# Expert padding moved ahead of the dispatched rows, with a wider tile table and the last block's scale-and-shift moved to VectorE

A Trainium2 kernel in raw Bass, reviewed for correctness before it was run.

## The reference

~~~python
import numpy as np
import jax
import jax.numpy as jnp
def _softmax(x, axis=-1):
    return jax.nn.softmax(x, axis=axis)
def _gelu(x):
    return jax.nn.gelu(x, approximate=True)
def _silu(x):
    return jax.nn.silu(x)
def _sigmoid(x):
    return jax.nn.sigmoid(x)
def _layernorm(x, axis=-1, eps=1e-05):
    m = jnp.mean(x, axis=axis, keepdims=True)
    v = jnp.var(x, axis=axis, keepdims=True)
    return (x - m) / jnp.sqrt(v + eps)
def _scatter_add(tgt, idx, src, axis=0):
    return tgt.at[idx].add(src)
def _segment_sum(src, seg, n):
    return jax.ops.segment_sum(src, seg, n)
kernel_name = 'mk_adaln_d1_jaxref_r8_c24b73'
def setup_inputs(seed: int=0):
    np.random.seed(seed)
    _w = jnp.asarray
    def _L0_attn_setup():
        import jax, jax.numpy as jnp
        import numpy as np
        B, S, D, H = (2, 256, 256, 16)
        HD = D // H
        key = jax.random.key(seed)
        kx, kq, kk, kv, ko = jax.random.split(key, 5)
        scale = 1.0 / np.sqrt(D)
        return {'x': jax.random.normal(kx, (B, S, D), dtype=jnp.float32), 'wq': jax.random.normal(kq, (D, D), dtype=jnp.float32) * scale, 'wk': jax.random.normal(kk, (D, D), dtype=jnp.float32) * scale, 'wv': jax.random.normal(kv, (D, D), dtype=jnp.float32) * scale, 'wo': jax.random.normal(ko, (D, D), dtype=jnp.float32) * scale}
    _L0_attn_in = _L0_attn_setup()
    def _L0_ffn_setup():
        import jax, jax.numpy as jnp
        import numpy as np
        HIDDEN = 256
        NUM_EXPERTS = 32
        TOP_K = 4
        D_MOE = 96
        D_SHARED = 512
        B, S = (1, 256)
        def _moe_forward(hidden_states, gate_w, gate_up_proj, down_proj, shared_gate_w, shared_up_w, shared_down_w, shared_expert_gate_w):
            Bb, Ss, d = hidden_states.shape
            x = hidden_states.reshape(-1, d)
            T = x.shape[0]
            router_logits = x @ gate_w.T
            routing_weights = jax.nn.softmax(router_logits.astype(jnp.float32), axis=-1)
            topk_w, topk_idx = jax.lax.top_k(routing_weights, TOP_K)
            topk_w = topk_w / (jnp.sum(topk_w, axis=-1, keepdims=True) + 1e-20)
            topk_w = topk_w.astype(x.dtype)
            comb = jnp.zeros((T, NUM_EXPERTS), x.dtype).at[jnp.arange(T)[:, None], topk_idx].add(topk_w)
            sh = jax.nn.silu(x @ shared_gate_w.T) * (x @ shared_up_w.T)
            shared_out = sh @ shared_down_w.T
            shared_gate = jax.nn.sigmoid(x @ shared_expert_gate_w.T)
            out0 = shared_gate * shared_out
            def body(acc, inp):
                gu_w, dn_w, w_e = inp
                gu = x @ gu_w.T
                gate, up = (gu[:, :D_MOE], gu[:, D_MOE:])
                h = jax.nn.silu(gate) * up
                y = h @ dn_w.T
                return (acc + w_e[:, None] * y, None)
            out, _ = jax.lax.scan(body, out0, (gate_up_proj, down_proj, comb.T))
            return out.reshape(Bb, Ss, d)
        key = jax.random.key(seed)
        ks = jax.random.split(key, 8)
        sc = 0.02
        return {'hidden_states': jax.random.normal(ks[0], (B, S, HIDDEN), jnp.float32), 'gate_w': jax.random.normal(ks[1], (NUM_EXPERTS, HIDDEN), jnp.float32) * sc, 'gate_up_proj': jax.random.normal(ks[2], (NUM_EXPERTS, 2 * D_MOE, HIDDEN), jnp.float32) * sc, 'down_proj': jax.random.normal(ks[3], (NUM_EXPERTS, HIDDEN, D_MOE), jnp.float32) * sc, 'shared_gate_w': jax.random.normal(ks[4], (D_SHARED, HIDDEN), jnp.float32) * sc, 'shared_up_w': jax.random.normal(ks[5], (D_SHARED, HIDDEN), jnp.float32) * sc, 'shared_down_w': jax.random.normal(ks[6], (HIDDEN, D_SHARED), jnp.float32) * sc, 'shared_expert_gate_w': jax.random.normal(ks[7], (1, HIDDEN), jnp.float32) * sc}
    _L0_ffn_in = _L0_ffn_setup()
    _L0_c = _w((lambda *s: np.random.randn(*s).astype(np.float32) * 0.05)(4, 256))
    _L0_wmod = _w((lambda *s: np.random.randn(*s).astype(np.float32) * 0.05)(256, 6 * 256) * 256 ** (-0.5))
    _d = {'L0_attn_x': _L0_attn_in['x'], 'L0_attn_wq': _L0_attn_in['wq'], 'L0_attn_wk': _L0_attn_in['wk'], 'L0_attn_wv': _L0_attn_in['wv'], 'L0_attn_wo': _L0_attn_in['wo'], 'L0_ffn_gate_w': _L0_ffn_in['gate_w'], 'L0_ffn_gate_up_proj': _L0_ffn_in['gate_up_proj'], 'L0_ffn_down_proj': _L0_ffn_in['down_proj'], 'L0_ffn_shared_gate_w': _L0_ffn_in['shared_gate_w'], 'L0_ffn_shared_up_w': _L0_ffn_in['shared_up_w'], 'L0_ffn_shared_down_w': _L0_ffn_in['shared_down_w'], 'L0_ffn_shared_expert_gate_w': _L0_ffn_in['shared_expert_gate_w'], 'L0_c': _L0_c, 'L0_wmod': _L0_wmod}
    _x0 = _d['L0_attn_x']
    _d['L0_attn_x'] = jax.random.normal(jax.random.fold_in(jax.random.key(seed), 1), (4, 512, 256), dtype=_x0.dtype)
    del _x0
    return _d
def reference(L0_attn_x, L0_attn_wq, L0_attn_wk, L0_attn_wv, L0_attn_wo, L0_ffn_gate_w, L0_ffn_gate_up_proj, L0_ffn_down_proj, L0_ffn_shared_gate_w, L0_ffn_shared_up_w, L0_ffn_shared_down_w, L0_ffn_shared_expert_gate_w, L0_c, L0_wmod):
    def _L0_attn_ref(x, wq, wk, wv, wo):
        import jax, jax.numpy as jnp
        import numpy as np
        B, S, D, H = (2, 256, 256, 16)
        HD = D // H
        bsz, seqlen, dim = x.shape
        xq = (x @ wq.T).reshape(bsz, seqlen, H, HD)
        xk = (x @ wk.T).reshape(bsz, seqlen, H, HD)
        xv = (x @ wv.T).reshape(bsz, seqlen, H, HD)
        scores = jnp.einsum('bqhd,bkhd->bhqk', xq, xk)
        probs = jax.nn.softmax(scores.astype(jnp.float32), axis=-1).astype(xq.dtype)
        out = jnp.einsum('bhqk,bkhd->bqhd', probs, xv).reshape(bsz, seqlen, dim)
        return out @ wo.T
    def _L0_ffn_ref(hidden_states, gate_w, gate_up_proj, down_proj, shared_gate_w, shared_up_w, shared_down_w, shared_expert_gate_w):
        import jax, jax.numpy as jnp
        import numpy as np
        HIDDEN = 256
        NUM_EXPERTS = 32
        TOP_K = 4
        D_MOE = 96
        D_SHARED = 512
        B, S = (1, 256)
        def _moe_forward(hidden_states, gate_w, gate_up_proj, down_proj, shared_gate_w, shared_up_w, shared_down_w, shared_expert_gate_w):
            Bb, Ss, d = hidden_states.shape
            x = hidden_states.reshape(-1, d)
            T = x.shape[0]
            router_logits = x @ gate_w.T
            routing_weights = jax.nn.softmax(router_logits.astype(jnp.float32), axis=-1)
            topk_w, topk_idx = jax.lax.top_k(routing_weights, TOP_K)
            topk_w = topk_w / (jnp.sum(topk_w, axis=-1, keepdims=True) + 1e-20)
            topk_w = topk_w.astype(x.dtype)
            comb = jnp.zeros((T, NUM_EXPERTS), x.dtype).at[jnp.arange(T)[:, None], topk_idx].add(topk_w)
            sh = jax.nn.silu(x @ shared_gate_w.T) * (x @ shared_up_w.T)
            shared_out = sh @ shared_down_w.T
            shared_gate = jax.nn.sigmoid(x @ shared_expert_gate_w.T)
            out0 = shared_gate * shared_out
            def body(acc, inp):
                gu_w, dn_w, w_e = inp
                gu = x @ gu_w.T
                gate, up = (gu[:, :D_MOE], gu[:, D_MOE:])
                h = jax.nn.silu(gate) * up
                y = h @ dn_w.T
                return (acc + w_e[:, None] * y, None)
            out, _ = jax.lax.scan(body, out0, (gate_up_proj, down_proj, comb.T))
            return out.reshape(Bb, Ss, d)
        return _moe_forward(hidden_states, gate_w, gate_up_proj, down_proj, shared_gate_w, shared_up_w, shared_down_w, shared_expert_gate_w)
    x = L0_attn_x
    mod = (_silu(L0_c) @ L0_wmod).reshape(L0_c.shape[0], 6, 1, -1)
    sa, ca, ga, sb, cb, gb = (mod[:, 0], mod[:, 1], mod[:, 2], mod[:, 3], mod[:, 4], mod[:, 5])
    ga = (2 * (ga >= 0) - 1) * jnp.maximum(jnp.abs(ga), 0.25)
    gb = (2 * (gb >= 0) - 1) * jnp.maximum(jnp.abs(gb), 0.25)
    h = _layernorm(x, axis=-1) * (1 + ca) + sa
    x = x + ga * _L0_attn_ref(h, L0_attn_wq, L0_attn_wk, L0_attn_wv, L0_attn_wo)
    h = _layernorm(x, axis=-1) * (1 + cb) + sb
    x = x + gb * _L0_ffn_ref(h, L0_ffn_gate_w, L0_ffn_gate_up_proj, L0_ffn_down_proj, L0_ffn_shared_gate_w, L0_ffn_shared_up_w, L0_ffn_shared_down_w, L0_ffn_shared_expert_gate_w)
    return x
_drawn_inputs = setup_inputs
def setup_inputs(seed=0):
    import zlib
    import numpy as np
    out = dict(_drawn_inputs(seed))
    spreads = {}
    factors = {'L0_ffn_gate_w': 8.0,
     'L0_ffn_gate_up_proj': 8.0,
     'L0_ffn_down_proj': 8.0,
     'L0_ffn_shared_gate_w': 8.0,
     'L0_ffn_shared_up_w': 8.0,
     'L0_ffn_shared_down_w': 8.0,
     'L0_ffn_shared_expert_gate_w': 8.0}
    for name, (base, spread) in spreads.items():
        noise = np.random.default_rng([zlib.crc32(name.encode()), seed]).standard_normal(out[name].shape)
        drawn = base * np.exp(spread * noise) if base else spread * noise
        out[name] = jnp.asarray(drawn.astype(out[name].dtype))
    for name, factor in factors.items():
        out[name] = (out[name] * factor).astype(out[name].dtype)
    return out
~~~

## The kernel before

This version passed the check below.

Parts that the change does not touch are left out, as marked.

~~~python
from contextlib import ExitStack
import concourse.bass as bass
from concourse import mybir
ALU = mybir.AluOpType
ACT = mybir.ActivationFunctionType
AXX = mybir.AxisListType.X
F32 = mybir.dt.float32
F32R = mybir.dt.float32r
I32 = mybir.dt.int32
U32 = mybir.dt.uint32
P = 128
B, S, D = 4, 512, 256
H, HD = 16, 16
KD = D // P
TJ = S // P
NT = B * TJ
G = 4
NG = H // G
E, TOPK, DM, DS = 32, 4, 96, 512
CAP = B * S + P
MT = B * S * TOPK // P + E
ROW = D + 2
SKIP = 1 << 20
NY = B * S * TOPK
EPS = 1e-5
XP = 8
YP = 4
CR = 8
DVE_STEPS = 31
POOL_STEPS = 43
class Steps:
    def __init__(self, eng, sem):
        self.eng, self.sem, self.base, self.n = eng, sem, 0, 0
    def did(self, ins):
        ins.then_inc(self.sem, 1)
        self.n += 1
    def wait(self):
        self.eng.wait_ge(self.sem, self.base + self.n)
    def then(self, ins):
        self.did(ins)
        self.wait()
    def enter(self, i, per):
# ... lines 43 to 46 left out
class Turn:
    ORDER = (
# ... lines 49 to 54 left out
        ("MAX3", "pre"), ("SG3", "post"), ("OUT2", "att"), ("SU3", "post"), ("MOD6", "mod"), ("SD0", "post"), ("MOD7", "mod"), ("SD1", "post"))
    def __init__(self, b, kinds, before, loop_from=None):
        self.b, self.kinds = b, kinds
        self.att, self.pre, self.post, self.mod, self.end = (kind in kinds for kind in ("att", "pre", "post", "mod", "end"))
# ... lines 59 to 67 left out
def adaln_moe_kernel(nc, x_in, wq, wk, wv, wo, gate, up, down, sgate, sup, sdown, c_in, wmod_in, out):
    ctx = ExitStack()
    with ctx:
        def sb(name, shape, dt=F32):
            return ctx.enter_context(nc.sbuf_tensor(name, shape, dt))
        def sem(name):
            return ctx.enter_context(nc.semaphore(name))
        def overlay(first, second):
            made, ends = [], []
            for specs in (first, second):
                with ExitStack() as here:
                    for name, shape, dt in specs:
                        made.append(here.enter_context(nc.sbuf_tensor(name, shape, dt)))
                    ends.append(nc.sbuf_base)
            sb(f"{first[0][0]}_{second[0][0]}", [P, max(ends) - nc.sbuf_base], mybir.dt.uint8)
            return made
        q_stack, k_stack, probs, up_sb, down_sb = overlay(
            [("q_stack", [P, H, S], F32R), ("k_stack", [P, H, S], F32R), ("probs", [P, 2 * G, S], F32)],
            [("up_sb", [P, KD * E * 2 * DM], F32), ("down_sb", [DM, E * D], F32)])
        comb = up_sb[:, 0:CR * TOPK * D].rearrange("p (r n) -> p r n", r=CR)
        wmod, c_rep, wo_sb, h2, sh_tanh, onehot, picked, lgT, ex, rank, chosen = overlay(
            [("wmod", [P, KD, 6 * D], F32), ("c_rep", [P, KD, B, P], F32), ("wo_sb", [P, KD, D], F32)],
            [("h2", [P, TJ, ROW], F32), ("sh_tanh", [P, 2, S], F32), ("onehot", [P, TJ * TOPK, E], F32),
             ("picked", [P, TJ * TOPK, E], F32), ("lgT", [E + 1, S], F32), ("ex", [P, TJ, E + TOPK], F32),
             ("rank", [P, TJ, E], F32), ("chosen", [P, TJ, E], F32)])
        qk_hi, sh_hidT = overlay([("qk_hi", [P, 4, S], F32R)], [("sh_hidT", [P, 4, S], F32)])
        xn, qk_lo = overlay([("xn", [P, TJ, D], F32)], [("qk_lo", [P, 4, S], F32R)])
        y_sb = qk_lo[:, :, :].bitcast(F32).rearrange("p c (h d) -> p (c h) d", h=2)
        o_norm, e_hid, e_hidT = overlay(
            [("o_norm", [P, TJ, D], F32)], [("e_hid", [P, 2, 2 * DM], F32), ("e_hidT", [DM, 2, 2 * P], F32)])
        v_ext, v_new, hT, oT_raw, max_hi, max_lo, xe, e_silu, tabf, tab, cnt, past, past_n = overlay(
            [("v_ext", [P, TJ, H, 32], F32), ("v_new", [P, TJ, H, HD], F32), ("hT", [P, KD, S], F32),
             ("oT_raw", [P, S], F32), ("max_hi", [G, S], F32R), ("max_lo", [G, S], F32R)],
            [("xe", [P, 2 * XP, ROW], F32), ("e_silu", [P, 2, 2 * DM], F32), ("tabf", [1, 2 * P], F32), ("tab", [1, P], I32), ("cnt", [P, E], F32),
             ("past", [P, E], F32), ("past_n", [P, E], F32)])
        oT = sb("oT", [P, KD, S])
        h2T = oT
        xeT = oT
        x = sb("x", [P, NT * D])
        wq_sb, wk_sb, wv_sb = (sb(n, [P, KD, D]) for n in ("wq_sb", "wk_sb", "wv_sb"))
        wo_g = sb("wo_g", [P, B * KD * D])
        mod_b = sb("mod_b", [P, B * 3 * D])
        gate_sb = sb("gate_sb", [P, KD, E + 1])
        sgate_sb, sup_sb = (sb(n, [P, KD, DS]) for n in ("sgate_sb", "sup_sb"))
# ... lines 112 to 116 left out
        gtmp = sb("gtmp", [P, 2, D])
        pad_rows = sb("pad_rows", [P, ROW])
        bn = sb("bn", [P, NT, 6])
        mv = sb("mv", [P, NT, 2])
# ... lines 121 to 128 left out
        rsum = sb("rsum", [P, TJ, G])
        iota_e, base_i = sb("iota_e", [P, E], I32), sb("base_i", [P, E], I32)
        iota_ef, base_f = sb("iota_ef", [P, E]), sb("base_f", [P, E])
        thr_i, thr_f = sb("thr_i", [P, NT], I32), sb("thr_f", [P, NT])
        tile_i, tile_f = sb("tile_i", [P, 1], I32), sb("tile_f", [P, 1])
        home = sb("home", [P, NT * TOPK], I32)
        lg = sb("lg", [P, TJ, E + 1])
        v8 = sb("v8", [P, TJ, 8])
        i8 = sb("i8", [P, TJ, 8], U32)
        z4, s4, sgt = (sb(n, [P, TJ]) for n in ("z4", "s4", "sgt"))
        p4, w4, e4 = (sb(n, [P, TJ, TOPK]) for n in ("p4", "w4", "e4"))
        sg = sb("sg", [P, NT])
        before = sb("before", [P, TJ + 1, E])
        slot_f = sb("slot_f", [P, TJ * TOPK])
        slot_i = sb("slot_i", [P, TJ * TOPK], I32)
        ntile, ctile = sb("ntile", [P, E]), sb("ctile", [P, E])
        tcol = sb("tcol", [P, 4])
        tcol2 = sb("tcol2", [P, 2])
        pad_at = sb("pad_at", [P, E // 2], I32)
        ps = ctx.enter_context(nc.psum_tensor("ps", [P, 8, 512], F32))
        scr = nc.dram_tensor("qk_scratch", [B * 8, P, S], F32, kind="Internal").ap()
        xs = nc.dram_tensor("dispatched", [E * CAP + P, ROW], F32, kind="Internal").ap()
        yk = nc.dram_tensor("results", [NY, D], F32, kind="Internal").ap()
        mod_ld, w_ld, sh_ld, up_ld = sem("mod_ld"), sem("w_ld"), sem("sh_ld"), sem("up_ld")
        x_ld = [sem(f"x_ld{i}") for i in range(B)]
        pool_s, dve_s, consts = sem("pool_s"), sem("dve_s"), sem("consts")
        c_exp, c_rep_s, stats, rstd_s, nmr_s, modT_ps, modT_s = (
            sem(n) for n in ("c_exp", "c_rep_s", "stats", "rstd_s", "nmr_s", "modT_ps", "modT_s"))
# ... lines 157 to 162 left out
        st_full, exp_done, pv_done, o_free, v_in_place = (
            sem(n) for n in ("st_full", "exp_done", "pv_done", "o_free", "v_in_place"))
        stats2, rstd2_s, tanh_s = sem("stats2"), sem("rstd2_s"), sem("tanh_s")
        h2_ready, ex_in, ex_out, chosen_s, slots_s = (
            sem(n) for n in ("h2_ready", "ex_in", "ex_out", "chosen_s", "slots_s"))
        h2_norm, top_s, weights_s = sem("h2_norm"), sem("top_s"), sem("weights_s")
        disp = [sem(f"disp{j}") for j in range(TJ)]
# ... lines 170 to 177 left out
        SC, ST, O, MISC = (0, 1), (2, 3, 4), 5, (6, 7)
# ... lines 179 to 185 left out
        last = Turn(B - 1, {"att", "post"}, [at_loop[m] + (LOOP1 - LOOP0) * per_turn[m] for m in range(2)])
        drain = Turn(B, {"post", "end"}, [last.base[m] + last.count[m] for m in range(2)])
        all_uses = [drain.base[m] + drain.count[m] for m in range(2)]
        PAIRS = MT // 2
        def apart(eng):
            eng.sem_inc(passed, 1)
        def full(eng, t, name):
            m, n = t.use(name)
            eng.wait_ge(misc_full[m], n + 1)
            return ps[:, MISC[m], :]
        def frees(ins, t, name):
            ins.then_inc(misc_free[t.use(name)[0]], 1)
        def own_free(eng, t, name):
            m, n = t.use(name)
            eng.wait_ge(misc_free[m], n + 1)
        def above(eng, sem_, value):
            if not isinstance(value, int) or value > 0:
                eng.wait_ge(sem_, value)
        def pad(eng, lo, hi):
            eng.wait_ge(tab_s, 1)
            if lo == 0:
                eng.dma_start(xs[E * CAP:E * CAP + P, :], pad_rows[:, :]).then_inc(pad_s, 16)
            with eng.Fori(lo, hi, 1) as i:
                word = eng.value_load(pad_at[0:1, bass.ds(i, 1)], min_val=0, max_val=(1 << 24) - 1)
                for half, n in ((0, word & 4095), (1, word >> 12)):
                    at = nc.s_assert_within(n, 0, B * S) + (2 * CAP * i + half * CAP)
                    eng.dma_start(xs[bass.ds(at, P), :], pad_rows[:, :]).then_inc(pad_s, 16)
        block = ctx.enter_context(nc.Block())
        @block.sync
        def _(sp):
            sp.dma_start(cT[:, :].rearrange("p (k b) -> p k b", k=KD), c_in.rearrange("(k p) b -> p k b", p=P)).then_inc(mod_ld, 16)
            sp.dma_start(wmod[:, :, :], wmod_in.rearrange("(k p) n -> p k n", p=P)).then_inc(mod_ld, 16)
            for w_d, w_s in ((wq, wq_sb), (wk, wk_sb), (wv, wv_sb), (wo, wo_sb), (gate, gate_sb)):
                sp.dma_start(w_s[:, :, :], w_d.rearrange("(k p) n -> p k n", p=P)).then_inc(w_ld, 16)
            for w_d, w_s in ((sgate, sgate_sb), (sup, sup_sb), (sdown, sdown_sb)):
                sp.dma_start(w_s[:, :, :], w_d.rearrange("(k p) n -> p k n", p=P)).then_inc(sh_ld, 16)
            def spill_half(t, half):
# ... lines 223 to 226 left out
                for comp, src in ((0, qk_hi), (1, qk_lo)):
                    sp.dma_start(scr[bass.ds(8 * (t.b + 1) + 4 * half + 2 * comp, 2), :, :].rearrange("q p n -> p q n"),
                                 src[:, 2 * half:2 * half + 2, :].bitcast(F32)).then_inc(spill[half], 16)
            def load_group(b, g):
# ... lines 231 to 239 left out
            def max_rows(t, g):
                sp.wait_ge(consts, 3)
                m, n = t.use(f"MAX{g}")
                sp.wait_ge(misc_free[m], n + 1)
# ... lines 244 to 261 left out
                spill_half(lead, half)
                load_group(0, 2 * half)
                if half == 0:
                    load_group(0, 1)
            max_rows(lead, 3)
            turn(first)
            with sp.Fori(LOOP0, LOOP1, 1) as b:
                turn(middle(b))
            turn(last)
            sp.wait_ge(pv_done, 4 * NG * B)
            sp.wait_ge(h2_ready, B)
            for k in range(KD):
                sp.dma_start(up_sb[:, k * E * 2 * DM:(k + 1) * E * 2 * DM],
                             up[k * P:(k + 1) * P, :]).then_inc(up_ld, 16)
            sp.dma_start(down_sb[:, :], down).then_inc(up_ld, 16)
            pad(sp, 0, E // 4)
            sp.wait_ge(pad_s, 16 * (E + 1))
            for j in range(TJ):
                sp.wait_ge(disp[j], 16 * B * TOPK)
            def load_pair(q, r):
                word = sp.value_load(tab[0:1, bass.ds(P // 2 + q, 1)], min_val=0, max_val=(1 << 20) - 1)
                for half, place in ((0, word & 1023), (1, word >> 10)):
                    at = nc.s_assert_within(place, 0, E * CAP // P) * P
                    sp.dma_start(xe[:, 2 * r + half, :], xs[bass.ds(at, P), :]).then_inc(xe_ld[r], 16)
            for r in range(XP):
                load_pair(r, r)
            with sp.Fori(1, PAIRS // XP, 1) as i:
                for r in range(XP):
                    sp.wait_ge(y_out[r % YP], 32 * (XP // YP * (i - 1) + r // YP + 1))
                    apart(sp)
                    load_pair(XP * i + r, r)
            for r in range(YP):
                sp.wait_ge(y_out[r], 32 * (PAIRS // YP))
# ... lines 295 to 297 left out
                sp.dma_start(comb[:, t % CR, :], yk[t * P * TOPK:(t + 1) * P * TOPK, :].rearrange(
                    "(p k) d -> p (k d)", k=TOPK)).then_inc(comb_ld[t % CR], 16)
        @block.gpsimd
        def _(pool):
            st = Steps(pool, pool_s)
            st.did(pool.memset(ident[:, :], 0.0))
            st.did(pool.memset(ones[:, :], 1.0))
            st.did(pool.memset(upper[:, :], 1.0))
            st.did(pool.iota(iota_e[:, :], pattern=[[1, E]], base=0, channel_multiplier=0))
            st.did(pool.iota(base_i[:, :], pattern=[[CAP, E]], base=0, channel_multiplier=0))
            st.did(pool.iota(thr_i[:, :], pattern=[[P, NT]], base=0, channel_multiplier=0))
            st.did(pool.iota(tile_i[:, :], pattern=[[0, 1]], base=0, channel_multiplier=1))
            st.did(pool.iota(home[:, :], pattern=[[P * TOPK, NT], [1, TOPK]], base=0, channel_multiplier=TOPK))
            st.did(pool.memset(mhalf[:, :], -0.5))
            st.did(pool.memset(pad_rows[:, :], 0.0))
            st.did(pool.memset(before[:, TJ, :], 0.0))
            st.wait()
            st.did(pool.affine_select(out=ident[:, :], in_=ident[:, :], compare_op=ALU.not_equal, fill=1.0, base=0,
                                      pattern=[[-1, P]], channel_multiplier=1))
            st.did(pool.affine_select(out=upper[:, :], in_=upper[:, :], compare_op=ALU.is_gt, fill=0.0, base=0,
                                      pattern=[[1, P]], channel_multiplier=-1))
            st.did(pool.iota(pad_rows[:, D:D + 1].bitcast(I32), pattern=[[0, 1]], base=SKIP, channel_multiplier=0))
            st.wait()
            pool.sem_inc(consts, 1)
            def deviations(lo, hi, turn):
                pool.wait_ge(stats, turn)
                st.then(pool.tensor_scalar(veps[:, lo:hi], mv[:, lo:hi, 1], EPS, None, ALU.add))
                pool.tensor_tensor(rstd[:, lo:hi], veps[:, lo:hi], mhalf[:, lo:hi], ALU.pow).then_inc(rstd_s, 1)
                pool.wait_ge(rstd_s, turn)
            deviations(0, TJ, 1)
            pool.memset(v_ext[:, :, :, :], 1.0).then_inc(consts, 1)
            pool.wait_ge(consts, 2)
            st.then(pool.memset(k_stack[64:128, :, :].bitcast(F32), 0.0))
            st.then(pool.memset(k_stack[64:66, :, :].bitcast(F32), 1.0))
            pool.memset(q_stack[64:128, :, :].bitcast(F32), 0.0).then_inc(consts, 1)
            pool.wait_ge(consts, 3)
            deviations(TJ, NT, 2)
            def place_values(b, g, t):
                if t is not None:
                    m, n = t.use("V1")
                    pool.wait_ge(misc_free[m], n + 1)
# ... lines 339 to 344 left out
            def second_norm(t):
                p = t.b - 1
                pool.wait_ge(stats2, p + 1)
                apart(pool)
                st.then(pool.tensor_scalar(veps[:, 0:TJ], mv2[:, :, 1], EPS, None, ALU.add))
                st.then(pool.tensor_tensor(rstd2[:, :], veps[:, 0:TJ], mhalf[:, 0:TJ], ALU.pow))
                st.then(pool.tensor_tensor(nmr2[:, :], mv2[:, :, 0], rstd2[:, :], ALU.mult))
                apart(pool)
                pool.tensor_scalar(nmr2[:, :], nmr2[:, :], -1.0, None, ALU.mult).then_inc(rstd2_s, 1)
                pool.wait_ge(h2_norm, p + 1)
                apart(pool)
                st.then(pool.tensor_tensor(h2[:, :, 0:D], h2[:, :, 0:D],
                                           mod_b[:, bass.ds(p * (3 * D) + D, D)].unsqueeze(1).to_broadcast([P, TJ, D]), ALU.mult))
                pool.tensor_tensor(h2[:, :, 0:D], h2[:, :, 0:D],
                                   mod_b[:, bass.ds(p * (3 * D), D)].unsqueeze(1).to_broadcast([P, TJ, D]), ALU.add).then_inc(h2_ready, 1)
                pool.wait_ge(h2_ready, p + 1)
                apart(pool)
            def choices(t):
                pool.wait_ge(top_s, t.b)
# ... lines 364 to 387 left out
            def dispatch(t):
# ... lines 389 to 393 left out
                for k in range(TOPK):
                    for j in range(TJ):
# ... lines 396 to 403 left out
                        pool.indirect_dma_start(out=xs, out_offset=bass.IndirectOffsetOnAxis(
                            ap=slot_i[:, TOPK * j + k:TOPK * j + k + 1], axis=0), in_=h2[:, j, :], in_offset=None).then_inc(disp[j], 16)
                for j in range(TJ):
                    pool.wait_ge(disp[j], 64 * p + 64)
# ... lines 408 to 418 left out
            with pool.Fori(0, PAIRS // XP, 1) as i:
                for r in range(XP):
                    pool.wait_ge(y_done, XP * i + r + 1)
                    apart(pool)
                    for half in range(2):
# ... lines 424 to 432 left out
        def _(act):
# ... lines 434 to 438 left out
            def normalise(t):
# ... lines 440 to 443 left out
                for j in range(TJ):
                    act.activation(xn[:, j, :], x[:, bass.ds((TJ * n + j) * D, D)], ACT.Identity,
                                   scale=rstd[:, bass.ds(TJ * n + j, 1)], bias=nmr[:, bass.ds(TJ * n + j, 1)]).then_inc(xn_ready, 1)
            def to_hT(t, k):
                n = t.b + 1
# ... lines 449 to 461 left out
            def outputs_out(b, g):
                act.wait_ge(pv_done, 16 * b + 4 * g)
                act.activation(oT_raw[:, :], ps[:, O, :], ACT.Copy).then_inc(o_free, 1)
            def copy_out(t, name, to, part=None):
                src = full(act, t, name)
                frees(act.activation(to, src if part is None else part(src), ACT.Copy), t, name)
            def second_norm(t):
                p = t.b - 1
                act.wait_ge(rstd2_s, p + 1)
                for j in range(TJ):
                    ins = act.activation(h2[:, j, 0:D], x[:, bass.ds((TJ * p + j) * D, D)], ACT.Identity,
                                         scale=rstd2[:, j:j + 1], bias=nmr2[:, j:j + 1])
                ins.then_inc(h2_norm, 1)
            def tanh_gate(t, c):
                act.activation(sh_tanh[:, c % 2, :], full(act, t, f"SG{c}"), ACT.Tanh, scale=0.5).then_inc(tanh_s, 1)
# ... lines 477 to 529 left out
            for m in range(2):
                values_out(lead, m)
            neg_max_hi(lead, 3)
            act.wait_ge(nmr_s, 2)
            turn(first)
            with act.Fori(LOOP0, LOOP1, 1) as b:
                turn(middle(b))
            turn(last)
            turn(drain)
            pad(act, E // 4, E // 2)
            def silu(q, r):
                act.wait_ge(u_full, q + 1)
                above(act, hid_s, q - 1)
                act.activation(e_silu[:, r % 2, :].rearrange("p (h n) -> p h n", h=2),
                               ps[:, 2 + r % 2, 0:4 * DM].rearrange("p (h n) -> p h n", h=2)[:, :, 0:DM], ACT.Silu).then_inc(esilu_s, 1)
            def result_out(q, r, i=0):
                act.wait_ge(y_full, q + 1)
                above(act, y_out[r % YP], 32 * (XP // YP * i + r // YP))
                y_at = 2 * (r % YP)
                act.activation(y_sb[:, y_at:y_at + 2, :].rearrange("p h d -> p (h d)"), ps[:, 6 + r % 2, :],
                               ACT.Copy).then_inc(y_done, 1)
            def hidden_out(q, r):
                act.wait_ge(ht_full, q + 1)
                above(act, y_full, q - 1)
                act.activation(e_hidT[:, r % 2, :], ps[0:DM, 4 + r % 2, 0:2 * P], ACT.Copy).then_inc(ht_done, 1)
            def slot(i, q, r, begun, ended=0):
                if begun >= 1 and ended < 1:
# ... lines 557 to 574 left out
        def _(pe):
# ... lines 576 to 581 left out
            mm.then_inc(modT_ps, 1)
            pe.wait_ge(consts, 1)
            def claim(t, name):
                m, n = t.use(name)
# ... lines 586 to 688 left out
            def table(t):
                pe.wait_ge(tcol_s, 1)
                bank = claim(t, "TAB")
                for c in range(2):
# ... lines 693 to 709 left out
            def between(t, g, u):
# ... lines 711 to 740 left out
                if g == 1:
# ... lines 742 to 745 left out
                    if t.post and u == 12:
                        pe.wait_ge(h2_ready, t.b)
                        for k in range(KD):
                            rows_to_columns(t, f"HT{k}", h2, k)
# ... lines 750 to 807 left out
            pe.wait_ge(up_ld, 48)
            pe.wait_ge(tab_s, 1)
            def experts(w):
                word = pe.value_load(tab[0:1, bass.ds(w, 1)], min_val=0, max_val=(1 << 20) - 1)
# ... lines 812 to 869 left out
        def _(dve):
            st = Steps(dve, dve_s)
            def statistics(lo, hi, turn):
                for t in range(lo, hi):
                    if t % TJ == 0:
# ... lines 875 to 879 left out
                ins.then_inc(stats, 1)
            def minus_mean_over_deviation(lo, hi, turn):
                dve.wait_ge(rstd_s, turn)
                dve.scalar_tensor_tensor(out=nmr[:, lo:hi], in0=mv[:, lo:hi, 0], scalar=-1.0, in1=rstd[:, lo:hi],
                                         op0=ALU.mult, op1=ALU.mult).then_inc(nmr_s, 1)
            statistics(0, TJ, 1)
            dve.wait_ge(c_exp, 1)
# ... lines 887 to 889 left out
            dve.tensor_copy(c_rep[:, :, :, :].rearrange("p k b n -> p (k b) n"),
                            cT[:, :].unsqueeze(2).to_broadcast([P, KD * B, P])).then_inc(c_rep_s, 1)
            minus_mean_over_deviation(0, TJ, 1)
            dve.wait_ge(modT_ps, 1)
            st.then(dve.tensor_copy(modT[:, 0:KD * B], ps[:, 0, 0:KD * B]))
            dve.tensor_scalar(modT[:, KD * B:], ps[:, 0, KD * B:2 * KD * B], 1.0, None, ALU.add).then_inc(modT_s, 1)
            def rest_of_qk(t, c):
                m, n = t.use(f"QK{c}")
                dve.wait_ge(hi_done, 4 * (t.b + 1) + c + 1)
                frees(dve.tensor_tensor(qk_lo[:, c, :], ps[:, MISC[m], :], qk_hi[:, c, :].bitcast(F32), ALU.subtract), t, f"QK{c}")
            def score_max(b, g, n):
                qt, i = divmod(n, G)
                dve.wait_ge(sc_full, 64 * b + 16 * g + n + 1)
                dve.tensor_reduce(max_q[:, g % 2, qt, i:i + 1], ps[:, SC[n % 2], :], AXX, ALU.max).then_inc(max_done, 1)
            def neg_max_lo(t, g):
                m, n = t.use(f"MAX{g}")
# ... lines 906 to 920 left out
            def modulation(t, s):
# ... lines 922 to 930 left out
                else:
                    guarded_gate(mod_b[:, at + 2 * D:at + 3 * D], bank[:, D:2 * D])
                    frees(dve.tensor_scalar(mod_b[:, at + D:at + 2 * D], bank[:, 0:D], 1.0, None, ALU.add), t, f"MOD{s}")
            def residual(t, m):
                bank = full(dve, t, f"WO{m}")
                two = x[:, bass.ds((t.b - 1) * (TJ * D) + 2 * m * D, 2 * D)]
                frees(dve.tensor_tensor(two, bank, two, ALU.add), t, f"WO{m}")
            def statistics2(t, m):
                p = t.b - 1
                own_free(dve, t, f"WO{m}")
                apart(dve)
                for j in (2 * m, 2 * m + 1):
                    st.did(dve.bn_stats(bn[:, j, :], x[:, bass.ds((TJ * p + j) * D, D)]))
                if m:
                    st.wait()
                    apart(dve)
                    for j in range(TJ):
                        ins = dve.bn_aggr(mv2[:, j, :], bn[:, j, :])
                    ins.then_inc(stats2, 1)
            def top_logits(t):
                own_free(dve, t, "LGT")
                apart(dve)
                for j in range(TJ):
                    st.did(dve.max(v8[:, j, :], lg[:, j, 0:E]))
            def top_experts(t):
                st.wait()
                apart(dve)
                for j in range(TJ):
                    st.did(dve.max_index(i8[:, j, :], v8[:, j, :], lg[:, j, 0:E]))
                top = v8[:, :, 0:1]
                dve.tensor_tensor(ex[:, :, 0:E], lg[:, :, 0:E], top.to_broadcast([P, TJ, E]), ALU.subtract).then_inc(ex_in, 1)
                dve.tensor_tensor(ex[:, :, E:E + TOPK], v8[:, :, 0:TOPK], top.to_broadcast([P, TJ, TOPK]),
                                  ALU.subtract).then_inc(ex_in, 1)
            def choices_of_one(t):
                st.wait()
                st.then(dve.tensor_copy(e4[:, :, :], i8[:, :, 0:TOPK]))
                dve.tensor_tensor(onehot[:, :, :], iota_ef[:, :].unsqueeze(1).to_broadcast([P, TJ * TOPK, E]),
                                  e4[:, :, :].rearrange("p j k -> p (j k)").unsqueeze(2).to_broadcast([P, TJ * TOPK, E]),
                                  ALU.is_equal).then_inc(top_s, 1)
            def weights(t):
# ... lines 971 to 975 left out
                st.then(dve.tensor_reduce(s4[:, :], p4[:, :, :], AXX, ALU.add))
                st.then(dve.tensor_scalar(s4[:, :], s4[:, :], 1e-20, None, ALU.add))
                st.then(dve.reciprocal(s4[:, :], s4[:, :]))
                st.did(dve.tensor_tensor(w4[:, :, :], p4[:, :, :], s4[:, :].unsqueeze(2).to_broadcast([P, TJ, TOPK]), ALU.mult))
                st.then(dve.tensor_scalar(sgt[:, :], sgt[:, :], 2.0, 2.0, ALU.mult, ALU.add))
                dve.reciprocal(sg[:, bass.ds(p * TJ, TJ)], sgt[:, :]).then_inc(weights_s, 1)
            def ranks_out(t):
                bank = full(dve, t, "RANK")
                frees(dve.tensor_tensor(rank[:, :, :], bank[:, 0:TJ * E].rearrange("p (j e) -> p j e", e=E),
                                        base_f[:, :].unsqueeze(1).to_broadcast([P, TJ, E]), ALU.add), t, "RANK")
            def slots(t):
                own_free(dve, t, "RANK")
                st.then(dve.tensor_tensor(picked[:, :, :].rearrange("p (j k) e -> p j k e", k=TOPK),
                                          onehot[:, :, :].rearrange("p (j k) e -> p j k e", k=TOPK),
                                          rank[:, :, :].unsqueeze(2).to_broadcast([P, TJ, TOPK, E]), ALU.mult))
                st.then(dve.tensor_reduce(slot_f[:, :], picked[:, :, :], AXX, ALU.add))
                dve.tensor_copy(slot_i[:, :], slot_f[:, :]).then_inc(slots_s, 1)
            def tile_table(t):
                frees(dve.tensor_copy(cnt[:, :], full(dve, t, "CNT")[:, 0:E]), t, "CNT")
                own_free(dve, t, "CNT")
                two = cnt[:, :].rearrange("p (e h) -> p e h", h=2)
                st.did(dve.scalar_tensor_tensor(out=pad_at[:, :], in0=two[:, :, 1], scalar=4096.0, in1=two[:, :, 0],
                                                op0=ALU.mult, op1=ALU.add))
                over = gtmp[:, :, :].rearrange("p a e -> p (a e)").rearrange("p (e r) -> p e r", r=NT)
                st.then(dve.tensor_tensor(over, cnt[:, :].unsqueeze(2).to_broadcast([P, E, NT]),
                                          thr_f[:, :].unsqueeze(1).to_broadcast([P, E, NT]), ALU.is_gt))
                st.then(dve.tensor_reduce(ntile[:, :], over, AXX, ALU.add))
                st.then(dve.tensor_tensor_scan(ctile[:, :], ones[:, 0:E], ntile[:, :], 0.0, ALU.mult, ALU.add))
                st.then(dve.tensor_scalar(past[:, :], ctile[:, :], tile_f[:, 0:1], None, ALU.is_le))
                st.did(dve.tensor_reduce(tcol[:, 0:1], past[:, :], AXX, ALU.add))
                st.then(dve.tensor_tensor(past_n[:, :], past[:, :], ntile[:, :], ALU.mult))
                st.then(dve.tensor_reduce(tcol[:, 1:2], past_n[:, :], AXX, ALU.add))
                st.did(dve.tensor_tensor(tcol[:, 2:3], tile_f[:, :], tcol[:, 1:2], ALU.subtract))
                st.then(dve.tensor_scalar(tcol2[:, 0:1], tcol[:, 0:1], float(E - 1), None, ALU.min))
                st.then(dve.scalar_tensor_tensor(out=tcol[:, 3:4], in0=tcol[:, 0:1], scalar=float(CAP // P), in1=tcol[:, 2:3],
                                                 op0=ALU.mult, op1=ALU.add))
                dve.tensor_scalar(tcol2[:, 1:2], tcol[:, 3:4], float(E * CAP // P), None, ALU.min).then_inc(tcol_s, 1)
            def pack_table(t):
                frees(dve.tensor_copy(tabf[:, :], full(dve, t, "TAB")[0:1, 0:2 * P]), t, "TAB")
                own_free(dve, t, "TAB")
                four = tabf[:, 0:P].rearrange("o (w n) -> o w n", n=4)
                two = tabf[:, P:2 * P].rearrange("o (w n) -> o w n", n=2)
                for n in (2, 1, 0):
                    st.then(dve.scalar_tensor_tensor(out=four[:, :, 3], in0=four[:, :, 3], scalar=32.0, in1=four[:, :, n],
                                                     op0=ALU.mult, op1=ALU.add))
                st.then(dve.scalar_tensor_tensor(out=two[:, :, 1], in0=two[:, :, 1], scalar=1024.0, in1=two[:, :, 0],
                                                 op0=ALU.mult, op1=ALU.add))
                dve.tensor_copy(tab[:, 0:P // 4], four[:, :, 3])
                dve.tensor_copy(tab[:, P // 2:P], two[:, :, 1]).then_inc(tab_s, 1)
            def hidden_gate(t, c):
                bank = full(dve, t, f"SG{c}")
                dve.wait_ge(tanh_s, 4 * (t.b - 1) + c + 1)
                frees(dve.scalar_tensor_tensor(out=sh_tanh[:, c % 2, :], in0=sh_tanh[:, c % 2, :], scalar=1.0, in1=bank,
                                               op0=ALU.add, op1=ALU.mult), t, f"SG{c}")
            def hidden_up(t, c):
                if c == 0:
                    for half in range(2):
                        dve.wait_ge(spill[half], min(32 * (t.b + 2), 32 * B) if isinstance(t.b, int) else 32 * t.b + 64)
                bank = full(dve, t, f"SU{c}")
                own_free(dve, t, f"SG{c}")
                ins = dve.tensor_tensor(sh_hidT[:, c, :], sh_tanh[:, c % 2, :], bank, ALU.mult)
                frees(ins, t, f"SU{c}")
            def add_shared(t, m):
                p = t.b - 1
                bank = full(dve, t, f"SD{m}")
                for j in (2 * m, 2 * m + 1):
                    ins = dve.scalar_tensor_tensor(out=gtmp[:, j % 2, :], in0=bank[:, (j % 2) * D:(j % 2 + 1) * D],
                                                   scalar=sg[:, bass.ds(TJ * p + j, 1)],
                                                   in1=mod_b[:, bass.ds(p * (3 * D) + 2 * D, D)], op0=ALU.mult, op1=ALU.mult)
                    if j % 2:
# ... lines 1046 to 1052 left out
            def between(t, g, u):
# ... lines 1054 to 1064 left out
                    if t.post and u == 14:
                        statistics2(t, 0)
                    if t.mod and u == 13:
                        modulation(t, 1)
                elif t.att and u == 7:
                    divide(t, g - 1)
                if g == 1:
                    if t.post and u == 0:
                        statistics2(t, 1)
                    if t.pre and u == 2:
                        rest_of_qk(t, 3)
                    if t.mod and u in (12, 15):
                        modulation(t, {12: 2, 15: 3}[u])
                if g == 2:
                    if t.mod and u in (10, 14):
                        modulation(t, 2 + u // 4)
                    if t.post and u in (5, 10, 13):
                        hidden_gate(t, {5: 0, 10: 1, 13: 2}[u])
                    if t.post and u == 6:
# ... lines 1084 to 1121 left out
            statistics(TJ, NT, 2)
            dve.wait_ge(consts, 1)
            for to, of in ((iota_ef, iota_e), (base_f, base_i), (thr_f, thr_i), (tile_f, tile_i)):
                st.did(dve.tensor_copy(to[:, :], of[:, :]))
# ... lines 1126 to 1162 left out
            for t in range(NT):
                b = t // TJ
                dve.wait_ge(comb_ld[t % CR], 16 * (t // CR) + 16)
                dve.tensor_reduce(gtmp[:, t % 2, :], comb[:, t % CR, :].rearrange("p (k d) -> p d k", k=TOPK), AXX, ALU.add).then_inc(part_s, 1)
                dve.wait_ge(part_s, t + 1)
                if t >= CR:
                    dve.wait_ge(x3_done, t - CR + 1)
                dve.tensor_tensor(y_sb[:, t % CR, :], gtmp[:, t % 2, :], mod_b[:, (3 * b + 2) * D:(3 * b + 3) * D],
                                  ALU.mult).then_inc(prod_s, 1)
def kernel(**inputs):
    import numpy as _np
# ... lines 1174 to 1188 left out
    args = [nc.dram_tensor(k, v.shape, _mybir.dt.from_np(v.dtype), kind="ExternalInput").ap() for k, v in arrays.items()]
    out = nc.dram_tensor("out", (B, S, D), _mybir.dt.float32, kind="ExternalOutput").ap()
# ... lines 1191 to 1194 left out
~~~

## The change

Each expert's region of `xs` now begins with P constant pad rows, and real rows start at `e * CAP + P`. Padding therefore no longer depends on the expert counts and can be written as soon as the last attention turn has been issued. Tiles are counted back from the end of an expert's rows, so `tile_table` computes an absolute row `e*CAP + n - P*r`, and `tab` carries one unpacked row number per tile. In the drain turn the modulation of `h2` moves from GpSimd to VectorE to shorten the path to the router.

~~~diff
--- before.py
+++ after.py
@@ -16,9 +16,9 @@
 NT = B * TJ
 G = 4
 NG = H // G
 E, TOPK, DM, DS = 32, 4, 96, 512
-CAP = B * S + P
+CAP = P + B * S
 MT = B * S * TOPK // P + E
 ROW = D + 2
 SKIP = 1 << 20
 NY = B * S * TOPK
@@ -97,9 +97,9 @@
             [("o_norm", [P, TJ, D], F32)], [("e_hid", [P, 2, 2 * DM], F32), ("e_hidT", [DM, 2, 2 * P], F32)])
         v_ext, v_new, hT, oT_raw, max_hi, max_lo, xe, e_silu, tabf, tab, cnt, past, past_n = overlay(
             [("v_ext", [P, TJ, H, 32], F32), ("v_new", [P, TJ, H, HD], F32), ("hT", [P, KD, S], F32),
              ("oT_raw", [P, S], F32), ("max_hi", [G, S], F32R), ("max_lo", [G, S], F32R)],
-            [("xe", [P, 2 * XP, ROW], F32), ("e_silu", [P, 2, 2 * DM], F32), ("tabf", [1, 2 * P], F32), ("tab", [1, P], I32), ("cnt", [P, E], F32),
+            [("xe", [P, 2 * XP, ROW], F32), ("e_silu", [P, 2, 2 * DM], F32), ("tabf", [1, 2 * P], F32), ("tab", [1, 2 * P], I32), ("cnt", [P, E], F32),
              ("past", [P, E], F32), ("past_n", [P, E], F32)])
         oT = sb("oT", [P, KD, S])
         h2T = oT
         xeT = oT
@@ -141,11 +141,10 @@
         before = sb("before", [P, TJ + 1, E])
         slot_f = sb("slot_f", [P, TJ * TOPK])
         slot_i = sb("slot_i", [P, TJ * TOPK], I32)
         ntile, ctile = sb("ntile", [P, E]), sb("ctile", [P, E])
-        tcol = sb("tcol", [P, 4])
+        tcol = sb("tcol", [P, 6])
         tcol2 = sb("tcol2", [P, 2])
-        pad_at = sb("pad_at", [P, E // 2], I32)
         ps = ctx.enter_context(nc.psum_tensor("ps", [P, 8, 512], F32))
         scr = nc.dram_tensor("qk_scratch", [B * 8, P, S], F32, kind="Internal").ap()
         xs = nc.dram_tensor("dispatched", [E * CAP + P, ROW], F32, kind="Internal").ap()
         yk = nc.dram_tensor("results", [NY, D], F32, kind="Internal").ap()
@@ -200,17 +199,8 @@
             eng.wait_ge(misc_free[m], n + 1)
         def above(eng, sem_, value):
             if not isinstance(value, int) or value > 0:
                 eng.wait_ge(sem_, value)
-        def pad(eng, lo, hi):
-            eng.wait_ge(tab_s, 1)
-            if lo == 0:
-                eng.dma_start(xs[E * CAP:E * CAP + P, :], pad_rows[:, :]).then_inc(pad_s, 16)
-            with eng.Fori(lo, hi, 1) as i:
-                word = eng.value_load(pad_at[0:1, bass.ds(i, 1)], min_val=0, max_val=(1 << 24) - 1)
-                for half, n in ((0, word & 4095), (1, word >> 12)):
-                    at = nc.s_assert_within(n, 0, B * S) + (2 * CAP * i + half * CAP)
-                    eng.dma_start(xs[bass.ds(at, P), :], pad_rows[:, :]).then_inc(pad_s, 16)
         block = ctx.enter_context(nc.Block())
         @block.sync
         def _(sp):
             sp.dma_start(cT[:, :].rearrange("p (k b) -> p k b", k=KD), c_in.rearrange("(k p) b -> p k b", p=P)).then_inc(mod_ld, 16)
@@ -267,22 +257,23 @@
             turn(first)
             with sp.Fori(LOOP0, LOOP1, 1) as b:
                 turn(middle(b))
             turn(last)
+            sp.wait_ge(consts, 3)
+            with sp.Fori(0, E + 1, 1) as e:
+                sp.dma_start(xs[bass.ds(e * CAP, P), :], pad_rows[:, :]).then_inc(pad_s, 16)
             sp.wait_ge(pv_done, 4 * NG * B)
             sp.wait_ge(h2_ready, B)
             for k in range(KD):
                 sp.dma_start(up_sb[:, k * E * 2 * DM:(k + 1) * E * 2 * DM],
                              up[k * P:(k + 1) * P, :]).then_inc(up_ld, 16)
             sp.dma_start(down_sb[:, :], down).then_inc(up_ld, 16)
-            pad(sp, 0, E // 4)
             sp.wait_ge(pad_s, 16 * (E + 1))
             for j in range(TJ):
                 sp.wait_ge(disp[j], 16 * B * TOPK)
             def load_pair(q, r):
-                word = sp.value_load(tab[0:1, bass.ds(P // 2 + q, 1)], min_val=0, max_val=(1 << 20) - 1)
-                for half, place in ((0, word & 1023), (1, word >> 10)):
-                    at = nc.s_assert_within(place, 0, E * CAP // P) * P
+                for half in range(2):
+                    at = sp.value_load(tab[0:1, bass.ds(P + 2 * q + half, 1)], min_val=0, max_val=E * CAP)
                     sp.dma_start(xe[:, 2 * r + half, :], xs[bass.ds(at, P), :]).then_inc(xe_ld[r], 16)
             for r in range(XP):
                 load_pair(r, r)
             with sp.Fori(1, PAIRS // XP, 1) as i:
@@ -303,9 +294,9 @@
             st.did(pool.memset(ident[:, :], 0.0))
             st.did(pool.memset(ones[:, :], 1.0))
             st.did(pool.memset(upper[:, :], 1.0))
             st.did(pool.iota(iota_e[:, :], pattern=[[1, E]], base=0, channel_multiplier=0))
-            st.did(pool.iota(base_i[:, :], pattern=[[CAP, E]], base=0, channel_multiplier=0))
+            st.did(pool.iota(base_i[:, :], pattern=[[CAP, E]], base=P, channel_multiplier=0))
             st.did(pool.iota(thr_i[:, :], pattern=[[P, NT]], base=0, channel_multiplier=0))
             st.did(pool.iota(tile_i[:, :], pattern=[[0, 1]], base=0, channel_multiplier=1))
             st.did(pool.iota(home[:, :], pattern=[[P * TOPK, NT], [1, TOPK]], base=0, channel_multiplier=TOPK))
             st.did(pool.memset(mhalf[:, :], -0.5))
@@ -350,8 +341,11 @@
                 st.then(pool.tensor_tensor(rstd2[:, :], veps[:, 0:TJ], mhalf[:, 0:TJ], ALU.pow))
                 st.then(pool.tensor_tensor(nmr2[:, :], mv2[:, :, 0], rstd2[:, :], ALU.mult))
                 apart(pool)
                 pool.tensor_scalar(nmr2[:, :], nmr2[:, :], -1.0, None, ALU.mult).then_inc(rstd2_s, 1)
+                if t.end:
+                    pool.wait_ge(rstd2_s, p + 1)
+                    return
                 pool.wait_ge(h2_norm, p + 1)
                 apart(pool)
                 st.then(pool.tensor_tensor(h2[:, :, 0:D], h2[:, :, 0:D],
                                            mod_b[:, bass.ds(p * (3 * D) + D, D)].unsqueeze(1).to_broadcast([P, TJ, D]), ALU.mult))
@@ -535,9 +529,8 @@
             with act.Fori(LOOP0, LOOP1, 1) as b:
                 turn(middle(b))
             turn(last)
             turn(drain)
-            pad(act, E // 4, E // 2)
             def silu(q, r):
                 act.wait_ge(u_full, q + 1)
                 above(act, hid_s, q - 1)
                 act.activation(e_silu[:, r % 2, :].rearrange("p (h n) -> p h n", h=2),
@@ -946,8 +939,15 @@
                     apart(dve)
                     for j in range(TJ):
                         ins = dve.bn_aggr(mv2[:, j, :], bn[:, j, :])
                     ins.then_inc(stats2, 1)
+            def scale_and_shift(t):
+                p = t.b - 1
+                dve.wait_ge(h2_norm, p + 1)
+                st.then(dve.tensor_tensor(h2[:, :, 0:D], h2[:, :, 0:D],
+                                          mod_b[:, (3 * p + 1) * D:(3 * p + 2) * D].unsqueeze(1).to_broadcast([P, TJ, D]), ALU.mult))
+                dve.tensor_tensor(h2[:, :, 0:D], h2[:, :, 0:D],
+                                  mod_b[:, 3 * p * D:(3 * p + 1) * D].unsqueeze(1).to_broadcast([P, TJ, D]), ALU.add).then_inc(h2_ready, 1)
             def top_logits(t):
                 own_free(dve, t, "LGT")
                 apart(dve)
                 for j in range(TJ):
@@ -992,11 +992,8 @@
                 dve.tensor_copy(slot_i[:, :], slot_f[:, :]).then_inc(slots_s, 1)
             def tile_table(t):
                 frees(dve.tensor_copy(cnt[:, :], full(dve, t, "CNT")[:, 0:E]), t, "CNT")
                 own_free(dve, t, "CNT")
-                two = cnt[:, :].rearrange("p (e h) -> p e h", h=2)
-                st.did(dve.scalar_tensor_tensor(out=pad_at[:, :], in0=two[:, :, 1], scalar=4096.0, in1=two[:, :, 0],
-                                                op0=ALU.mult, op1=ALU.add))
                 over = gtmp[:, :, :].rearrange("p a e -> p (a e)").rearrange("p (e r) -> p e r", r=NT)
                 st.then(dve.tensor_tensor(over, cnt[:, :].unsqueeze(2).to_broadcast([P, E, NT]),
                                           thr_f[:, :].unsqueeze(1).to_broadcast([P, E, NT]), ALU.is_gt))
                 st.then(dve.tensor_reduce(ntile[:, :], over, AXX, ALU.add))
@@ -1004,25 +1001,29 @@
                 st.then(dve.tensor_scalar(past[:, :], ctile[:, :], tile_f[:, 0:1], None, ALU.is_le))
                 st.did(dve.tensor_reduce(tcol[:, 0:1], past[:, :], AXX, ALU.add))
                 st.then(dve.tensor_tensor(past_n[:, :], past[:, :], ntile[:, :], ALU.mult))
                 st.then(dve.tensor_reduce(tcol[:, 1:2], past_n[:, :], AXX, ALU.add))
+                cur = past_n
+                st.did(dve.tensor_scalar(cur[:, 0:1], past[:, 0:1], -1.0, 1.0, ALU.mult, ALU.add))
+                st.then(dve.tensor_tensor(cur[:, 1:E], past[:, 0:E - 1], past[:, 1:E], ALU.subtract))
+                st.then(dve.tensor_tensor(cur[:, :], cur[:, :], cnt[:, :], ALU.mult))
+                st.did(dve.tensor_reduce(tcol[:, 4:5], cur[:, :], AXX, ALU.add))
                 st.did(dve.tensor_tensor(tcol[:, 2:3], tile_f[:, :], tcol[:, 1:2], ALU.subtract))
+                st.did(dve.tensor_scalar(tcol[:, 3:4], past[:, E - 1:E], float(P), float(-P), ALU.mult, ALU.add))
                 st.then(dve.tensor_scalar(tcol2[:, 0:1], tcol[:, 0:1], float(E - 1), None, ALU.min))
-                st.then(dve.scalar_tensor_tensor(out=tcol[:, 3:4], in0=tcol[:, 0:1], scalar=float(CAP // P), in1=tcol[:, 2:3],
+                st.then(dve.scalar_tensor_tensor(out=tcol[:, 5:6], in0=tcol[:, 2:3], scalar=tcol[:, 3:4], in1=tcol[:, 4:5],
                                                  op0=ALU.mult, op1=ALU.add))
-                dve.tensor_scalar(tcol2[:, 1:2], tcol[:, 3:4], float(E * CAP // P), None, ALU.min).then_inc(tcol_s, 1)
+                dve.scalar_tensor_tensor(out=tcol2[:, 1:2], in0=tcol[:, 0:1], scalar=float(CAP), in1=tcol[:, 5:6],
+                                         op0=ALU.mult, op1=ALU.add).then_inc(tcol_s, 1)
             def pack_table(t):
                 frees(dve.tensor_copy(tabf[:, :], full(dve, t, "TAB")[0:1, 0:2 * P]), t, "TAB")
                 own_free(dve, t, "TAB")
                 four = tabf[:, 0:P].rearrange("o (w n) -> o w n", n=4)
-                two = tabf[:, P:2 * P].rearrange("o (w n) -> o w n", n=2)
                 for n in (2, 1, 0):
                     st.then(dve.scalar_tensor_tensor(out=four[:, :, 3], in0=four[:, :, 3], scalar=32.0, in1=four[:, :, n],
                                                      op0=ALU.mult, op1=ALU.add))
-                st.then(dve.scalar_tensor_tensor(out=two[:, :, 1], in0=two[:, :, 1], scalar=1024.0, in1=two[:, :, 0],
-                                                 op0=ALU.mult, op1=ALU.add))
                 dve.tensor_copy(tab[:, 0:P // 4], four[:, :, 3])
-                dve.tensor_copy(tab[:, P // 2:P], two[:, :, 1]).then_inc(tab_s, 1)
+                dve.tensor_copy(tab[:, P:2 * P], tabf[:, P:2 * P]).then_inc(tab_s, 1)
             def hidden_gate(t, c):
                 bank = full(dve, t, f"SG{c}")
                 dve.wait_ge(tanh_s, 4 * (t.b - 1) + c + 1)
                 frees(dve.scalar_tensor_tensor(out=sh_tanh[:, c % 2, :], in0=sh_tanh[:, c % 2, :], scalar=1.0, in1=bank,
@@ -1070,8 +1071,10 @@
                     divide(t, g - 1)
                 if g == 1:
                     if t.post and u == 0:
                         statistics2(t, 1)
+                    if t.end and u == 4:
+                        scale_and_shift(t)
                     if t.pre and u == 2:
                         rest_of_qk(t, 3)
                     if t.mod and u in (12, 15):
                         modulation(t, {12: 2, 15: 3}[u])
~~~

## The check

The check is the build for the chip, then a run in the instruction-level simulator with its race detector on. The run must end, and the outputs must be finite and agree with the reference within bounds. The ways it can end:

A. it passes
B. a data race: two accesses to the same memory (SBUF, PSUM or DRAM) that nothing orders, a PSUM bank conflict among them
C. a semaphore race: a wait that different increments can meet, or an increment or clear that is not ordered with a wait and can change what the wait sees
D. deadlock or hang: instructions wait on each other for ever, whether the build finds the cycle, the simulator stops, or the run times out
E. NaN or inf turns up in an output or on the way
F. wrong values: finite, but they differ from the reference by more than the check allows
G. a read of memory that was never written or still holds another tile's data, or an access out of bounds
H. the build refuses the kernel: no space, an operand or instruction that the hardware rules do not allow, or a check of the builder such as low-precision accumulation
I. the chip stops the program with an error

## The review, before the run

**Tile addresses.** `base_i` starts at P, so expert e's rows occupy `[e*CAP+P, e*CAP+P+n)`. With n ≤ 2048 and CAP = 2176 the region fits exactly.
- Tile r starts at `e*CAP + n - 128r`. The last tile starts between `e*CAP+1` and `e*CAP+128`, so every row it reads is either pad or dispatched.
- `past` is monotone, so `cur` is one-hot on the current expert and zero when all experts are past. `tcol[:, 3:4]` is -128 for a live tile and 0 for an idle one.
- Idle tiles read `E*CAP`, which is the 33rd pad block. The largest access ends at `E*CAP+P`, the size of `xs`.

**Numerics.** Values reach 69632, exact in fp32. `tcol2` is declared F32, so the transpose should keep 17 bits, though the PE lines of `table` are not shown.

**VectorE chain in `tile_table`.** `cur = past_n` is reused only after the reduce into `tcol[:, 1:2]`, which is an `st.then`. The `st.did` steps for columns 4, 2 and 3 are closed by the next `st.then`, before column 5 reads them. Safe.

**Overlay.** `tab` grows by 512 bytes. By the declared shapes, `past_n` then ends at byte 20480 of the overlay. `tab`, `cnt`, `past` and `past_n` stay under `max_hi` (18432–20480), and the overlay's maximum is unchanged. Indices into `tab` reach P + 95 = 223 < 256.

**`pad_s`.** `Fori(0, E + 1, 1)` gives 33 × 16 = 528, matching `sp.wait_ge(pad_s, 16 * (E + 1))`. `pad_rows` is covered by `consts`. Pad blocks and scattered rows are disjoint.

**`h2` in the drain.**
- ACT's `h2_norm` orders its writes before VectorE's multiply, and `st.then` separates the multiply from the add.
- The add raises `h2_ready` to 4. Increments 1–3 come from GpSimd, and the fourth follows them through `rstd2_s` and `h2_norm`, so no wait can be met by the wrong one.
- PE waits on `h2_ready`. GpSimd's dispatch follows through logits, `top_s` and `slots_s`.
- `stats2` is raised from u == 0, before the new wait at u == 4. No cycle is visible.

**`tab` on the sync engine: least trusted.** The writer is VectorE: `dve.tensor_copy(tab[:, P:2*P], tabf[:, P:2*P]).then_inc(tab_s, 1)`. The reader is `sp.value_load(tab[0:1, bass.ds(P + 2 * q + half, 1)], ...)`.

Before the change, `pad(sp, 0, E // 4)` began with `eng.wait_ge(tab_s, 1)`, and that wait also covered these loads. The helper is gone and no replacement wait appears.

What sp waits on after `turn(last)` is `consts`, `pv_done`, `h2_ready`, `pad_s` and `disp[j]`:
- The first four do not follow `pack_table`. `h2_ready` = 4 comes before the logits even exist.
- `disp[j]` = 256 comes from GpSimd's scatters, which need `slots_s`. Slots need only the ranks.
- The table is a separate chain: CNT, `tile_table`, a PE transpose, `pack_table`. Finishing dispatch does not imply the table was written unless VectorE runs `pack_table` before `slots`. That placement is in omitted lines, but slots feed the longer path and are likely first.

PE's own `pe.wait_ge(tab_s, 1)` does not hold back sp. The `y_out` waits in the later loop come too late for the first eight `load_pair` calls, which make sixteen reads.

Sixteen scatters probably outlast the table in time, so values may well be right. A detector that follows semaphores would still find an unordered write and read of `tab`. The Trainium architecture page ("The Big Picture") says engines are independent and synchronise only through semaphores.

**Removed ACT padding.** ACT does not read `tab` in the code shown, so losing its `tab_s` wait looks harmless.

Chances: A 0.24, B 0.61, C 0.02, D 0.03, E 0.01, F 0.03, G 0.03, H 0.02, I 0.01.

Forecast: B.

## The result

The version failed with a data race.

~~~text
RaceCondition: Single-core race (core 0)
READ(tab) without proper synchronization with prior op WRITE(tab) which is DVE instruction #624, but this READ is only synchronized with DVE instructions through #601.
Prior Instruction I-7905 : DVE TensorCopy out=[dt.int32@tab_set+128:[[256, 1], [1, 128]]] in=[dt.float32@tabf_set+128:[[256, 1], [1, 128]]]  update:S[tab_s]++1
Current Instruction I-471 :  SP TensorLoad wait:S[disp3]>=256 out=[R[SP_tmp_load_tab_470]] in=[dt.int32@tab_set+128:[[256, 1], [1, 1]]] 
~~~

## The repair

A later version passed the same check. Against the failing version:

~~~diff
--- before.py
+++ after.py
@@ -262,18 +262,19 @@
             with sp.Fori(0, E + 1, 1) as e:
                 sp.dma_start(xs[bass.ds(e * CAP, P), :], pad_rows[:, :]).then_inc(pad_s, 16)
             sp.wait_ge(pv_done, 4 * NG * B)
             sp.wait_ge(h2_ready, B)
             for k in range(KD):
                 sp.dma_start(up_sb[:, k * E * 2 * DM:(k + 1) * E * 2 * DM],
                              up[k * P:(k + 1) * P, :]).then_inc(up_ld, 16)
             sp.dma_start(down_sb[:, :], down).then_inc(up_ld, 16)
             sp.wait_ge(pad_s, 16 * (E + 1))
+            sp.wait_ge(tab_s, 1)
             for j in range(TJ):
                 sp.wait_ge(disp[j], 16 * B * TOPK)
             def load_pair(q, r):
                 for half in range(2):
                     at = sp.value_load(tab[0:1, bass.ds(P + 2 * q + half, 1)], min_val=0, max_val=E * CAP)
                     sp.dma_start(xe[:, 2 * r + half, :], xs[bass.ds(at, P), :]).then_inc(xe_ld[r], 16)
             for r in range(XP):
                 load_pair(r, r)
             with sp.Fori(1, PAIRS // XP, 1) as i:
~~~

## Why

**The fault.** The sync engine loads tile rows from `tab` without waiting for VectorE to write them.

The writer is the last line of `pack_table`: `dve.tensor_copy(tab[:, P:2 * P], tabf[:, P:2 * P]).then_inc(tab_s, 1)`. The reader is `at = sp.value_load(tab[0:1, bass.ds(P + 2 * q + half, 1)], ...)` in `load_pair`.

Before the change, the sync stream called `pad(sp, 0, E // 4)`, whose first line was `eng.wait_ge(tab_s, 1)`. Padding needed that wait for its own loads from `pad_at`, and it also covered every later load from `tab`. The change made padding independent of the counts and removed the helper with its wait. The reads of `tab` stayed.

**What sp still waits for.** After `turn(last)` the stream waits on `consts`, `pv_done`, `h2_ready`, `pad_s` and `disp[j]`. None of these is raised by `pack_table` or by anything shown to follow it. `disp[j]` reaches 256 when GpSimd's scatters land. Those need slot numbers, which come from `ranks_out` and `slots`. The table comes from a separate chain: the counts, `tile_table`, a PE step into `TAB`, then `pack_table`.

**The message.** It names the load at `tab_set+128`, with `wait:S[disp3]>=256`. Index 128 is `P + 2 * q + half` with q = 0 and half = 0, the first load of `load_pair(0, 0)`. The wait on `disp3` is the last one of the `for j in range(TJ)` loop in front of it.

The prior write is DVE #624, which carries `update:S[tab_s]++1`, and the load is ordered only through #601. The gap of 23 fits the code. As printed, `tile_table` issues 17 VectorE instructions and `pack_table` issues 6, and the sixth is the copy into `tab[:, P:2 * P]`. If the numbers count engine instructions and nothing is interleaved, #601 is the instruction just before `tile_table`. The last copy of `slots`, which raises `slots_s`, would fit there. The lines that place these calls are left out, so that identity is an inference.

**The repair.** The one added line, `sp.wait_ge(tab_s, 1)`, stands before the `disp` waits and before the first `load_pair`. `tab_s` is raised by the very copy that writes the half of `tab` that sp reads. All later loads follow in the same in-order stream, so the single wait covers them too. This cures the fault: it orders the write before the read and does not merely hide the access from the detector.

The printed diff holds no other change, and that version passed. The pad rows in front of each expert's region, the wider `tab`, the new address arithmetic, and `scale_and_shift` on VectorE therefore have no part in this failure. The removed ACT padding is tied to it in one way: ACT's pad writes also waited on `tab_s` and then raised `pad_s`, for whose full count sp waited, so the old code ordered sp's loads by a second path, and that path went with the helper too.

**Not settled.** The failing run does not show whether the early load would have returned old bytes, since the checker reports a missing order and no wrong value. The exact semaphore path that carries the ordering through #601 is not printed either.

## On a chip

Harm is possible but depends on timing: a load that ran early would take old bits as a row number, and by the declared shapes `tab` lies over `max_hi`, so `xe` could be filled from wrong rows or from an address outside `xs`. The scatters that sp awaits may usually outlast the table, and no chip run is shown. This rests on the code and on the Trainium skill's big-picture page, which says engines run in parallel and synchronise only through semaphores.

## The review in hindsight

The forecast of B was right, and it named the same write and read of `tab` as the tool. The deciding step was to ask what else the deleted helper did: "that wait also covered these loads. The helper is gone and no replacement wait appears." The review then went through each wait left on the sync engine and asked whether it follows `pack_table`, where it could have assumed that finished dispatch implies a finished table.

One link stayed open: whether VectorE runs `pack_table` before `slots`, which sits in lines left out. The review said so and judged slots likely first, and the message agrees, with the load ordered through #601 and the write at #624. A count of the printed instructions, 17 in `tile_table` and 6 in `pack_table`, matches that gap, but it could be used only once the message was known. One point was missed: the review judged that losing ACT's `tab_s` wait looked harmless because ACT does not read `tab`, but through `pad_s` that wait had also ordered sp's loads. The forecast does not depend on it.

## What to carry to other kernels

When a helper is deleted or moved, list the semaphore waits inside it and look for later reads that relied on them, on the same engine or on an engine that waits for what the helper raised. Here waits written for `pad_at` also ordered sp's reads of `tab`: sp's own wait, and ACT's through `pad_s`. For each read of a shared table, name the semaphore raised by the write itself, or by something that must follow it. A wait on a sibling branch of the same computation, such as finished scatters, does not order the table's branch unless what it waits for must follow the table's write, however much later it tends to finish.
